# Rotation of the panel-build PSUM banks in the second graph layer, with matching evacuation waits

A Trainium2 kernel in raw Bass, reviewed for correctness before it was run.

## The reference

~~~python
import numpy as np
import jax
import jax.numpy as jnp
def _softmax(x, axis=-1):
    return jax.nn.softmax(x, axis=axis)
def _gelu(x):
    return jax.nn.gelu(x, approximate=True)
def _silu(x):
    return jax.nn.silu(x)
def _sigmoid(x):
    return jax.nn.sigmoid(x)
def _layernorm(x, axis=-1, eps=1e-05):
    m = jnp.mean(x, axis=axis, keepdims=True)
    v = jnp.var(x, axis=axis, keepdims=True)
    return (x - m) / jnp.sqrt(v + eps)
def _scatter_add(tgt, idx, src, axis=0):
    return tgt.at[idx].add(src)
def _segment_sum(src, seg, n):
    return jax.ops.segment_sum(src, seg, n)
kernel_name = 'mk_gnn_resnorm_d2_gnn_r8_e5a633'
def setup_inputs(seed: int=0):
    np.random.seed(seed)
    _w = jnp.asarray
    def _rec_inputs():
        import jax
        import jax.numpy as jnp
        _gk = jax.random.key(seed)
        x = -0.0006008 + 1.001 * jax.random.normal(jax.random.fold_in(_gk, 1), (6250, 256), jnp.float32)
        src = jax.random.randint(jax.random.fold_in(_gk, 2), (100000,), 0, 6250, jnp.int32)
        dst = jnp.minimum((6250 * jax.random.uniform(jax.random.fold_in(_gk, 3), (100000,)) ** 2.0).astype(jnp.int32), 49999)
        _o = jnp.argsort(dst, stable=True)
        src = src[_o]
        dst = dst[_o]
        return (x, src, dst)
    x, src, dst = _rec_inputs()
    def _L0_gnn_setup():
        import jax, jax.numpy as jnp
        import numpy as np
        N_NODES = 1250
        N_EDGES = 40000
        D_IN = 256
        D_OUT = 256
        key = jax.random.key(seed)
        k1, k2, k3, k4 = jax.random.split(key, 4)
        x = jax.random.normal(k1, (N_NODES, D_IN), dtype=jnp.float32)
        edge_index = jax.random.randint(k2, (2, N_EDGES), 0, N_NODES, dtype=jnp.int64)
        weight = jax.random.normal(k3, (2 * D_IN, D_OUT), dtype=jnp.float32) / np.sqrt(2 * D_IN)
        bias = jax.random.normal(k4, (D_OUT,), dtype=jnp.float32)
        return {'x': x, 'edge_index': edge_index, 'weight': weight, 'bias': bias}
    _L0_gnn_all = _L0_gnn_setup()
    _L0_gnn_in = {k: v for k, v in _L0_gnn_all.items() if k in ('weight', 'bias')}
    del _L0_gnn_all
    def _L1_gnn_setup():
        import jax, jax.numpy as jnp
        import numpy as np
        N_NODES = 2048
        N_EDGES = 32768
        D_IN = 256
        D = 256
        H = 512
        E = 64
        TOP_K = 2
        CAP = 1024
        BN_EPS = 1e-05
        def _moe_ff(x, Wg, bg, w1, b1, w2, b2):
            N = x.shape[0]
            logits = x @ Wg + bg
            vals, idx = jax.lax.top_k(logits, TOP_K)
            gates = jax.nn.softmax(vals, axis=-1)
            e_flat = idx.reshape(-1)
            g_flat = gates.reshape(-1)
            tok = jnp.arange(N * TOP_K) // TOP_K
            order = jnp.argsort(e_flat)
            e_s, tok_s, g_s = (e_flat[order], tok[order], g_flat[order])
            counts = jnp.bincount(e_flat, length=E)
            offs = jnp.concatenate([jnp.zeros((1,), counts.dtype), jnp.cumsum(counts)[:-1]])
            rank = jnp.arange(N * TOP_K) - offs[e_s]
            valid = rank < CAP
            slot = jnp.where(valid, e_s * CAP + rank, E * CAP)
            buf = jnp.zeros((E * CAP + 1, D), x.dtype).at[slot].set(x[tok_s])
            h = buf[:E * CAP].reshape(E, CAP, D)
            h1 = jax.nn.gelu(jnp.einsum('ecd,edh->ech', h, w1) + b1[:, None, :], approximate=False)
            h2 = jnp.einsum('ech,ehd->ecd', h1, w2) + b2[:, None, :]
            out_buf = h2.reshape(E * CAP, D)
            y_s = jnp.where(valid[:, None], out_buf[jnp.minimum(slot, E * CAP - 1)], 0.0)
            return jnp.zeros((N, D), x.dtype).at[tok_s].add(g_s[:, None] * y_s)
        def _forward(feats, W_gc, b_gc, W_res, b_res, Wg, bg, w1, b1, w2, b2, gamma, beta, src, dst):
            n = feats.shape[0]
            ones = jnp.ones((src.shape[0],), feats.dtype)
            deg_out = jnp.clip(jax.ops.segment_sum(ones, src, num_segments=n), 1.0)
            deg_in = jnp.clip(jax.ops.segment_sum(ones, dst, num_segments=n), 1.0)
            h = feats * jax.lax.rsqrt(deg_out)[:, None]
            m = jax.ops.segment_sum(h[src], dst, num_segments=n) * jax.lax.rsqrt(deg_in)[:, None]
            gc = m @ W_gc + b_gc
            x = gc + (feats @ W_res + b_res)
            core = _moe_ff(x, Wg, bg, w1, b1, w2, b2)
            y = x + core
            mean = jnp.mean(y, axis=0)
            var = jnp.mean((y - mean) ** 2, axis=0)
            return (y - mean) * jax.lax.rsqrt(var + BN_EPS) * gamma + beta
        key = jax.random.key(seed)
        ks = jax.random.split(key, 16)
        s = lambda d: 1.0 / np.sqrt(d)
        inp = {'feats': jax.random.normal(ks[0], (N_NODES, D_IN), jnp.float32), 'W_gc': jax.random.normal(ks[1], (D_IN, D), jnp.float32) * s(D_IN), 'b_gc': jnp.zeros((D,), jnp.float32), 'W_res': jax.random.normal(ks[2], (D_IN, D), jnp.float32) * s(D_IN), 'b_res': jnp.zeros((D,), jnp.float32), 'Wg': jax.random.normal(ks[3], (D, E), jnp.float32) * s(D), 'bg': jnp.zeros((E,), jnp.float32), 'w1': jax.random.normal(ks[4], (E, D, H), jnp.float32) * s(D), 'b1': jnp.zeros((E, H), jnp.float32), 'w2': jax.random.normal(ks[5], (E, H, D), jnp.float32) * s(H), 'b2': jnp.zeros((E, D), jnp.float32), 'gamma': jnp.ones((D,), jnp.float32), 'beta': jnp.zeros((D,), jnp.float32), 'src': jax.random.randint(ks[6], (N_EDGES,), 0, N_NODES), 'dst': jax.random.randint(ks[7], (N_EDGES,), 0, N_NODES)}
        return inp
    _L1_gnn_all = _L1_gnn_setup()
    _L1_gnn_in = {k: v for k, v in _L1_gnn_all.items() if k in ('W_gc', 'b_gc', 'W_res', 'b_res', 'Wg', 'bg', 'w1', 'b1', 'w2', 'b2', 'gamma', 'beta')}
    del _L1_gnn_all
    return {'x': x, 'src': src, 'dst': dst, 'L0_gnn_weight': _L0_gnn_in['weight'], 'L0_gnn_bias': _L0_gnn_in['bias'], 'L1_gnn_W_gc': _L1_gnn_in['W_gc'], 'L1_gnn_b_gc': _L1_gnn_in['b_gc'], 'L1_gnn_W_res': _L1_gnn_in['W_res'], 'L1_gnn_b_res': _L1_gnn_in['b_res'], 'L1_gnn_Wg': _L1_gnn_in['Wg'], 'L1_gnn_bg': _L1_gnn_in['bg'], 'L1_gnn_w1': _L1_gnn_in['w1'], 'L1_gnn_b1': _L1_gnn_in['b1'], 'L1_gnn_w2': _L1_gnn_in['w2'], 'L1_gnn_b2': _L1_gnn_in['b2'], 'L1_gnn_gamma': _L1_gnn_in['gamma'], 'L1_gnn_beta': _L1_gnn_in['beta']}
def reference(x, src, dst, L0_gnn_weight, L0_gnn_bias, L1_gnn_W_gc, L1_gnn_b_gc, L1_gnn_W_res, L1_gnn_b_res, L1_gnn_Wg, L1_gnn_bg, L1_gnn_w1, L1_gnn_b1, L1_gnn_w2, L1_gnn_b2, L1_gnn_gamma, L1_gnn_beta):
    import jax
    import jax.numpy as jnp
    def _L0_gnn_ref(x, edge_index, weight, bias):
        import jax, jax.numpy as jnp
        import numpy as np
        N_NODES = 1250
        N_EDGES = 40000
        D_IN = 256
        D_OUT = 256
        n = x.shape[0]
        src, dst = (edge_index[0], edge_index[1])
        summed = jax.ops.segment_sum(x[src], dst, num_segments=n)
        deg = jax.ops.segment_sum(jnp.ones_like(src, dtype=x.dtype), dst, num_segments=n)
        agg = summed / jnp.maximum(deg, 1.0)[:, None]
        out = jnp.concatenate([x, agg], axis=-1) @ weight
        out = out / jnp.linalg.norm(out, axis=-1, keepdims=True)
        return out + bias
    def _L1_gnn_ref(feats, W_gc, b_gc, W_res, b_res, Wg, bg, w1, b1, w2, b2, gamma, beta, src, dst):
        import jax, jax.numpy as jnp
        import numpy as np
        N_NODES = 2048
        N_EDGES = 32768
        D_IN = 256
        D = 256
        H = 512
        E = 64
        TOP_K = 2
        CAP = 1024
        BN_EPS = 1e-05
        def _moe_ff(x, Wg, bg, w1, b1, w2, b2):
            N = x.shape[0]
            logits = x @ Wg + bg
            vals, idx = jax.lax.top_k(logits, TOP_K)
            gates = jax.nn.softmax(vals, axis=-1)
            e_flat = idx.reshape(-1)
            g_flat = gates.reshape(-1)
            tok = jnp.arange(N * TOP_K) // TOP_K
            order = jnp.argsort(e_flat)
            e_s, tok_s, g_s = (e_flat[order], tok[order], g_flat[order])
            counts = jnp.bincount(e_flat, length=E)
            offs = jnp.concatenate([jnp.zeros((1,), counts.dtype), jnp.cumsum(counts)[:-1]])
            rank = jnp.arange(N * TOP_K) - offs[e_s]
            valid = rank < CAP
            slot = jnp.where(valid, e_s * CAP + rank, E * CAP)
            buf = jnp.zeros((E * CAP + 1, D), x.dtype).at[slot].set(x[tok_s])
            h = buf[:E * CAP].reshape(E, CAP, D)
            h1 = jax.nn.gelu(jnp.einsum('ecd,edh->ech', h, w1) + b1[:, None, :], approximate=False)
            h2 = jnp.einsum('ech,ehd->ecd', h1, w2) + b2[:, None, :]
            out_buf = h2.reshape(E * CAP, D)
            y_s = jnp.where(valid[:, None], out_buf[jnp.minimum(slot, E * CAP - 1)], 0.0)
            return jnp.zeros((N, D), x.dtype).at[tok_s].add(g_s[:, None] * y_s)
        def _forward(feats, W_gc, b_gc, W_res, b_res, Wg, bg, w1, b1, w2, b2, gamma, beta, src, dst):
            n = feats.shape[0]
            ones = jnp.ones((src.shape[0],), feats.dtype)
            deg_out = jnp.clip(jax.ops.segment_sum(ones, src, num_segments=n), 1.0)
            deg_in = jnp.clip(jax.ops.segment_sum(ones, dst, num_segments=n), 1.0)
            h = feats * jax.lax.rsqrt(deg_out)[:, None]
            m = jax.ops.segment_sum(h[src], dst, num_segments=n) * jax.lax.rsqrt(deg_in)[:, None]
            gc = m @ W_gc + b_gc
            x = gc + (feats @ W_res + b_res)
            core = _moe_ff(x, Wg, bg, w1, b1, w2, b2)
            y = x + core
            mean = jnp.mean(y, axis=0)
            var = jnp.mean((y - mean) ** 2, axis=0)
            return (y - mean) * jax.lax.rsqrt(var + BN_EPS) * gamma + beta
        return _forward(feats, W_gc, b_gc, W_res, b_res, Wg, bg, w1, b1, w2, b2, gamma, beta, src, dst)
    edge_index = jnp.stack([src, dst])
    x = _layernorm(x + _L0_gnn_ref(x, edge_index, L0_gnn_weight, L0_gnn_bias), axis=-1)
    x = _layernorm(x + _L1_gnn_ref(x, L1_gnn_W_gc, L1_gnn_b_gc, L1_gnn_W_res, L1_gnn_b_res, L1_gnn_Wg, L1_gnn_bg, L1_gnn_w1, L1_gnn_b1, L1_gnn_w2, L1_gnn_b2, L1_gnn_gamma, L1_gnn_beta, src, dst), axis=-1)
    return x
_drawn_inputs = setup_inputs
def setup_inputs(seed=0):
    import zlib
    import numpy as np
    out = dict(_drawn_inputs(seed))
    spreads = {'L1_gnn_b_gc': (0.0, 0.1),
     'L1_gnn_b_res': (0.0, 0.1),
     'L1_gnn_bg': (0.0, 0.1),
     'L1_gnn_b1': (0.0, 0.292),
     'L1_gnn_b2': (0.0, 0.1),
     'L1_gnn_gamma': (1.0, 0.2),
     'L1_gnn_beta': (0.0, 0.1)}
    factors = {}
    for name, (base, spread) in spreads.items():
        noise = np.random.default_rng([zlib.crc32(name.encode()), seed]).standard_normal(out[name].shape)
        drawn = base * np.exp(spread * noise) if base else spread * noise
        out[name] = jnp.asarray(drawn.astype(out[name].dtype))
    for name, factor in factors.items():
        out[name] = (out[name] * factor).astype(out[name].dtype)
    return out
~~~

## The kernel before

This version passed the check below.

Parts that the change does not touch are left out, as marked.

~~~python
from contextlib import ExitStack
import concourse.bass as bass
from concourse import mybir
F32 = mybir.dt.float32
BF16 = mybir.dt.bfloat16
I32 = mybir.dt.int32
I16 = mybir.dt.int16
U8 = mybir.dt.uint8
F16 = mybir.dt.float16
U32 = mybir.dt.uint32
ALU = mybir.AluOpType
ACT = mybir.ActivationFunctionType
AX = mybir.AxisListType.X
P = 128
QUAD = 4
ROW = QUAD * P
WIN = 128
GROUP = 8
WINS = GROUP // QUAD
SPAN = 16
PANELS = P // SPAN
SPLIT = 25
PANEL_TILES = ((8, 9), (4, 21), (2, 58))
GROUP_PANELS = ((1, 1, 6), (1, 3, 4), (1, 1, 6), (1, 3, 4), (1, 1, 6), (1, 3, 4), (1, 1, 6), (1, 3, 4), (1, 1, 6),
                (0, 2, 6), (0, 2, 6))
WINDOW = 5
ADDS = 2
SEVEN = 7
PAD = 8191
LN_EPS = 1e-5
BN_EPS = 1e-5
CAP = 1024
BANK_ROWS = 2
NORM_BANKS = 2
RING = 8
AHEAD = 2
PAIR_SLOTS = 4
OVER = 1 << 20
# ... lines 39 to 77 left out
def gnn_kernel(nc, x, src, dst, w0, bias0, w_gc, b_gc, w_res, b_res, w_gate, b_gate,
               w1, b1, w2, b2, gamma, beta, out):
    N, D = x.shape
    EDGES = src.shape[0]
    NE, _, H = w1.shape
    DC = D // P
    HC = H // P
    NT = -(-N // P)
    LAST = N - (NT - 1) * P
    NWIN = -(-EDGES // (2 * GROUP * P)) * 2 * WINS
    ET = QUAD * NWIN
    IT = ET // (2 * GROUP)
    assert IT == NT and NT % 2 == 1 and NT % SEVEN == 0 and D == 2 * P and NE <= P
    TD, groups = dense_plan()
    ST = (ET - TD) // GROUP
    ND = len(groups)
    assert ST * GROUP + TD == ET and WINDOW * (ND + 1) < ST and NT <= ST and ST % 2 == 0
    QROW0 = TD // QUAD
    CODES = SPAN * NT
    HALVES = ((0, SPLIT), (SPLIT, NT))
    SLICES = DC * NT
    units_at = [[] for _ in range(ST)]
    slices_at = [(0, 0, 0)] * ST
    for w, units in enumerate(groups):
        for u, unit in enumerate(units):
            units_at[WINDOW * w + u * WINDOW // len(units)].append((w,) + unit)
        for k in range(WINDOW):
            slices_at[WINDOW * (w + 1) + k] = (w, SLICES * k // WINDOW, SLICES * (k + 1) // WINDOW)
    first_unit, first_panel, first_code = [], [], []
    u = p = 0
    for units in units_at:
        first_unit.append(u)
        first_panel.append(p)
        u += len(units)
        p += sum(last for unit in units for _, _, _, _, last in unit[2])
    NU, NPAN = u, p
    panels_by = [PANELS * (w + 1) for w in range(ND)]
    assert NU * QUAD == TD and NPAN == PANELS * ND
    def panel_adds(st):
        w, k = st // WINDOW - 2, st % WINDOW
        return [(w, ADDS * k + j) for j in range(ADDS)] if 0 <= w < ND and ADDS * k < PANELS else []
    acc_sparse, acc_dense, acc_final = [], [], []
    a = 0
    for L in range(2):
# ... lines 122 to 124 left out
        for st in range(ST + 1):
            if st > 0:
                a += WINS
                acc_sparse[L].append(a)
            a += len(panel_adds(st))
            if len(acc_dense[L]) == st // WINDOW - 2 and st % WINDOW == PANELS // ADDS - 1:
                acc_dense[L].append(a)
        acc_final.append(a)
    hist_first = [sum(WINS + len(units_at[k]) for k in range(st)) for st in range(ST)]
    HU = WINS * ST + NU
    FULL = EDGES // ROW
    REST = EDGES - FULL * ROW
    NG7 = NT // SEVEN
    CH = -(-NWIN // P)
    LASTROWS = NWIN - (CH - 1) * P
    ACCW = NT * P + WIN - 16
    assert ACCW >= N + WIN and ACCW >= NT * P
    ASSIGN = 2 * N
    YROWS = 2 * NT * P
    TURNS = -(-NT // 4)
    SLOTS = NE * CAP
    MAXBLK = NE + ASSIGN // P
    BL = -(-(MAXBLK + 8) // 8) * 8
    h_d = nc.dram_tensor("h_scratch", (NT * P, D), F32).ap()
    x2_d = nc.dram_tensor("x2_scratch", (NT * P, D), F32).ap()
    y_d = nc.dram_tensor("y_scratch", (YROWS, D), F32).ap()
    y01_d = nc.dram_tensor("y01_scratch", (NT * P, D), F32).ap()
    slot_d = nc.dram_tensor("slot_scratch", (SLOTS + P, 1), I32).ap()
    with ExitStack() as ctx:
        def sb(name, shape, dt):
            return ctx.enter_context(nc.sbuf_tensor(name, shape, dt))
        def sem(name):
            return ctx.enter_context(nc.semaphore(name))
        acc = sb("acc", [P, DC, ACCW], F32)
        X = sb("X", [P, NT, D], F32)
        Y = sb("Y", [P, NT, D], F32)
# ... lines 161 to 166 left out
        lohi_t = sb("lohi_t", [P, 4, ET], U8)
        win_row = sb("win_row", [1, NWIN - QROW0 + NPAN], I32)
        gath = sb("gath", [P, 2, GROUP, D], F32)
        onehot = sb("onehot", [P, 2, GROUP, WIN], F32)
        oh_lo = sb("oh_lo", [P, 2, 2, 4, P], BF16)
        oh_hi = sb("oh_hi", [P, 2, 2, 4, NT], BF16)
        xs = sb("xs", [P, D], F32)
# ... lines 174 to 180 left out
        bias_s = sb("bias_s", [P, D], F32)
        bias2_s = sb("bias2_s", [P, D], F32)
        ys = bias2_s
        zero_s = sb("zero_s", [P, D], F32)
        bg_s = sb("bg_s", [P, NE], F32)
        rdeg = sb("rdeg", [P, 6, NT], F32)
        DEG_IN, DEG_OUT, R_IN, RS_IN, RS_OUT, TMP = range(6)
        flag_s = sb("flag_s", [1, 1], I32)
        small = sb("small", [P, 8], F32)
        ones_f = sb("ones_f", [P, P], F32)
        ids_t = sb("ids_t", [P, NT, 2], I32)
        vals_t = sb("vals_t", [P, NT, 2], F32)
        blk_n = sb("blk_n", [1, 1], I32)
        banks = [ctx.enter_context(nc.psum_tensor(f"bank{i}", [P, 512], F32)) for i in range(8)]
        WINB = banks[0:2]
        HISTB = [banks[2][:, NT * k:NT * (k + 1)] for k in range(2)]
        TB, MB = banks[3][:, 0:D], banks[3][:, D:2 * D]
        DB = banks[4:6]
        BB = banks[6:8]
        yflat = Y[:, :, :].rearrange("p t d -> p (t d)")
        panel = yflat.rearrange("p (b h n) -> p b h n", b=2, h=NT)
        codes = [codes3[:, k, :] for k in range(3)] + [
            w0_s[:, DC:2 * DC, :].rearrange("p c n -> p (c n)")[:, 0:CODES // 2].bitcast(BF16)]
        RC = len(codes)
        cols = CH * ROW
        srcI, dstI = (yflat[:, k * cols:(k + 1) * cols].bitcast(I32) for k in range(2))
        srcF, dstF = (yflat[:, k * cols:(k + 1) * cols] for k in range(2, 4))
        srcT, dstT, relT, maskT, hiT, tmpT, srcN, dstN = (
            yflat[:, 4 * cols + k * ET:4 * cols + (k + 1) * ET] for k in range(8))
        rows = yflat[0:1, 4 * cols + 8 * ET:]
        half_min, row_min = rows[:, 0:2 * NWIN], rows[:, 2 * NWIN:3 * NWIN]
        pair_min = rows[:, 3 * NWIN:3 * NWIN + PANEL_TILES[0][1]]
        base_row = rows[:, 3 * NWIN + QUAD * 4:3 * NWIN + QUAD * 4 + ET]
        assert 4 * cols + 8 * ET + 3 * NWIN + QUAD * 4 + ET <= NT * D
        wmin = small[:, 0:2 * CH]
        gflat = gath[:, :, :, :].rearrange("p a k d -> p (a k d)")
        aflat = acc[:, :, :].rearrange("p c n -> p (c n)")
        at = [0]
        def carve(flat, n, pattern=None, dt=F32, **dims):
            a = flat[:, at[0]:at[0] + n]
            at[0] += n
            if dt is not F32:
                a = a.bitcast(dt)
            return a.rearrange(pattern, **dims) if pattern else a
        sums_s = carve(gflat, 2 * D, "p (b c n) -> p b c n", b=2, c=DC)
        blk_e, blk_s, blk_new = (gflat[0:1, 2 * D + k * BL:2 * D + (k + 1) * BL].bitcast(I32) for k in range(3))
# ... lines 227 to 238 left out
        PAIR = 2 * 2 * D
# ... lines 240 to 245 left out
        G = SEVEN
# ... lines 247 to 257 left out
        ids_s = carve(gflat, 4 * G, "p (b t k) -> p b t k", b=2, t=G, dt=I32)
        pick = oh_lo[:, :, :, :, :].rearrange("p a s t n -> p (a s t n)").bitcast(F32)[:, 0:2 * G * NE] \
            .rearrange("p (t k e) -> p t k e", t=G, k=2)
        prod = onehot[:, :, :, :].rearrange("p a k w -> p (a k w)")[:, 0:2 * G * NE] \
# ... lines 262 to 288 left out
        FARW = 448
        NFAR = NT * P // FARW
        assert NFAR * FARW == NT * P and FARW <= 512 and FARW <= GROUP * WIN
        at[0] = GROUP * D
        iota_far = carve(gflat, FARW)
# ... lines 294 to 399 left out
        rows_rooted = sem("rows_rooted")
        norm_known = sem("norm_known")
        out_ready = sem("out_ready")
        out_stored = sem("out_stored")
        def spaced_wait(eng, s, count):
            if isinstance(count, int):
                wait_count(eng, s, count)
            else:
                eng.wait_ge(s, count)
                eng.sem_inc(spacer, 1)
        def parts(tiles):
            if isinstance(tiles[-1], int) and tiles[-1] == NT - 1:
                return [(0, 2, P, 0), (2, 2, P, 1), (4, 2, P, 2), (6, 1, LAST, 3)]
            return [(0, 2, P, 0), (2, 2, P, 1), (4, 3, P, 2)]
        turn_units = [(i, min(4, NT - i)) for i in range(0, NT, 4)]
        pair_units = [(i, min(2, NT - i)) for i in range(0, NT, 2)]
        bank_units = [(i, min(BANK_ROWS, NT - i)) for i in range(0, NT, BANK_ROWS)]
        norm_groups = [bank_units[u:u + NORM_BANKS] for u in range(0, len(bank_units), NORM_BANKS)]
        def tokens(i, n):
            return min(N - P * i, P * n)
        def tile_rows(d, first, n, rows):
            return d[ds(first, n * rows), :].rearrange("(t p) d -> p t d", p=rows)
        def bcast(vec, n=P):
            return vec.rearrange("(a n) -> a n", a=1).to_broadcast([n, vec.shape[0]])
        def load_w2(eng, e, b, cond=None):
            eng.dma_start(w2_s[:, b, :, :], w2[ds(e, 1), :, :].rearrange(
                "a (c p) d -> p (a c) d", p=P), cond=cond).then_inc(w2_full[b], 16)
            eng.dma_start(b2_s[:, b, :], b2[ds(e, 1), :].to_broadcast([P, D]), cond=cond
                         ).then_inc(w2_full[b], 16)
        def weights_of(eng, blk):
            e = eng.value_load(blk_e[0:1, ds(blk, 1)], min_val=0, max_val=NE - 1)
            return e, eng.value_load(blk_new[0:1, ds(blk, 1)], min_val=0, max_val=1) > 0
        block = ctx.enter_context(nc.Block())
        @block.sync
        def _(sp):
            n_full = FULL - (CH - 1) * P
            for vec, t, loaded in ((src, srcI, src_in), (dst, dstI, dst_in)):
# ... lines 437 to 480 left out
            def store_h(_, tiles):
                for first, n, _, k in parts(tiles):
                    sp.wait_ge(h_ready, tiles[first] + n)
                    sp.dma_start(tile_rows(h_d, P * tiles[first], n, P), Y[:, ds(tiles[first], n), :]
                                 ).then_inc(h_stored[k], 16)
            in_sevens(sp, NT, store_h)
# ... lines 487 to 500 left out
            def load_ids(blk, b):
                first = sp.value_load(blk_s[0:1, ds(blk, 1)], min_val=0, max_val=SLOTS)
                sp.dma_start(bids_all[:, ds(blk, 1)], slot_d[ds(first, P), :]).then_inc(bid_full[b], 16)
            def load_w1(e, b, cond=None):
                sp.dma_start(w1_s[:, b, :, :], w1[ds(e, 1), :, :].rearrange(
                    "a (c p) h -> p (a c) h", p=P), cond=cond).then_inc(w1_full[b], 16)
                sp.dma_start(b1r_s[0:HC, b, :], b1[ds(e, 1), :].rearrange(
                    "a (c p) -> (a c) p", p=P), cond=cond).then_inc(w1_full[b], 16)
            load_ids(0, 0)
# ... lines 510 to 543 left out
            for g, units in enumerate(norm_groups):
# ... lines 545 to 547 left out
                sp.dma_start(tile_rows(out, P * i, n, rows), X[0:rows, i:i + n, :]).then_inc(out_stored, 16)
            sp.wait_ge(out_stored, 16 * len(norm_groups))
        @block.gpsimd
        def _(pool):
# ... lines 552 to 598 left out
            def stage(_, tiles):
                for i in tiles:
                    pool.tensor_tensor(X[:, ds(i, 1), :], X[:, ds(i, 1), :], bias_s[:, :].unsqueeze(1), ALU.add
                                       ).then_inc(x_biased, 1)
                if len(tiles) == 2:
                    spaced_wait(pool, sums_mm, tiles[1] - 1)
                    pool.tensor_copy(sums_s[:, 1, :, :], acc[:, :, ds(P * tiles[1], P)]).then_inc(sums_staged[1], 1)
# ... lines 606 to 629 left out
            def store_slots(_, groups):
                for b, g in enumerate(groups):
                    spaced_wait(pool, slots_ready, g + 1)
                    for t in range(G):
                        rows = LAST if isinstance(g, int) and G * g + t == NT - 1 else P
                        for k in range(2):
                            pool.indirect_dma_start(
# ... lines 637 to 666 left out
        def _(act):
            for n, t in enumerate((srcT, srcT, dstT, dstT)):
# ... lines 669 to 671 left out
                act.activation(t[:, c * ROW:c * ROW + QUAD * m].rearrange("p (q h) -> p q h", h=QUAD),
                               banks[4 + n][:, :].rearrange("p (h q) -> p q h", h=QUAD)[:, 0:m, :],
                               ACT.Copy).then_inc(tabs_done, 1)
            def copy_xs(L, i):
                wait_count(act, x_turned, NT * L + i)
                act.activation(xs[:, :], X[:, i, :], ACT.Copy).then_inc(xs_ready, 1)
            def turned_x(L, i):
                act.wait_ge(x_turned, NT * L + i + 1)
                act.activation(xT[:, :, :], TB[:, 0:D].rearrange("p (c n) -> p c n", c=DC),
                               ACT.Copy).then_inc(xT_ready, 1)
            def keep_panels(st):
                n = first_panel[st]
                code = QUAD * first_unit[st]
                for w, _, unit_parts in units_at[st]:
                    for slot, _, tiles, _, last in unit_parts:
                        code += tiles
                        if last:
                            act.wait_ge(code_done, code)
                            wait_count(act, dense_done, w - 1)
                            for k, (h0, h1) in enumerate(HALVES):
                                act.activation(panel[:, w % 2, h0:h1, SPAN * slot:SPAN * (slot + 1)],
                                               BB[k][:, 0:SPAN * (h1 - h0)].rearrange("p (h n) -> p h n", n=SPAN),
                                               ACT.Copy).then_inc(evac_done, 1)
                            n += 1
            act.wait_ge(x_in[0], 16)
            copy_xs(0, 0)
            act.wait_ge(fill_set, 2)
            for st in range(ST):
                if st < NT:
                    act.dma_start(y_d[2 * P * st:2 * P * (st + 1), :].rearrange("(p r) d -> p r d", p=P),
                                  zero_s[:, :].unsqueeze(1).to_broadcast([P, 2, D])).then_inc(y_cleared, 16)
                keep_panels(st)
                if st < NT:
                    turned_x(0, st)
                    if st + 1 < NT:
                        if (st + 1) % SEVEN == 0:
                            act.wait_ge(x_in[(st + 1) // SEVEN], 32 if st + 1 == NT - SEVEN else 16)
                        copy_xs(0, st + 1)
                    act.wait_ge(prep_mm, st + 1)
                    wait_count(act, ys_stored, 16 * st)
                    act.activation(ys[:, :], MB[:, 0:D], ACT.Copy).then_inc(prep_done, 1)
            act.wait_ge(deg_ready, 1)
            act.activation(rdeg[:, RS_IN, :], rdeg[:, R_IN, :], ACT.Sqrt)
            act.activation(rdeg[:, RS_OUT, :], rdeg[:, TMP, :], ACT.Sqrt).then_inc(sqrt_done, 1)
            act.wait_ge(sums_final, 1)
            def stage_first(i):
                spaced_wait(act, sums_mm, i - 1)
                act.activation(sums_s[:, 0, :, :], acc[:, :, ds(P * i, P)], ACT.Copy
                               ).then_inc(sums_staged[0], 1)
            def square(_, tiles):
                if len(tiles) == 2:
                    stage_first(tiles[0] + 2)
                for b, i in enumerate(tiles):
# ... lines 725 to 728 left out
            def squares_of(s, groups):
                n = G * len(groups)
                for q in range(0, n, 2):
                    square(q, [2 * G * s + t for t in (q, q + 1) if t < n])
# ... lines 733 to 739 left out
            def scale_h(group, tiles):
                for b, i in enumerate(tiles):
                    spaced_wait(act, x1_ready, i + 1)
                    act.activation(Y[:, ds(i, 1), :].rearrange("p a d -> p (a d)"), X[:, ds(i, 1), :].rearrange("p a d -> p (a d)"), ACT.Copy,
                                   scale=rdeg[:, RS_OUT, ds(i, 1)]).then_inc(h_ready, 1)
            in_sevens(act, NT, scale_h)
# ... lines 746 to 750 left out
            def stage_sums(tiles):
                for b, i in enumerate(tiles):
                    spaced_wait(act, sums_mm, NT + i - 1)
                    act.activation(sums_s[:, b, :, :], acc[:, :, ds(P * i, P)], ACT.Copy
                                   ).then_inc(sums_staged[b], 1)
            def keep_x2(tiles):
                for b, i in enumerate(tiles):
                    act.wait_ge(x2_turned, i + 1)
                    act.activation(x2T[:, b, :, :], banks[2 + b][:, 0:D].rearrange("p (c n) -> p c n", c=DC),
                                   ACT.Copy).then_inc(x2T_ready, 1)
                for b, i in enumerate(tiles):
                    spaced_wait(act, x2_ready, i + 1)
                    act.activation(Y[:, ds(i, 1), :].rearrange("p a d -> p (a d)"), x2_s[:, b, :], ACT.Copy
                                   ).then_inc(x2_kept, 1)
                ahead = [i + 4 for i in tiles]
# ... lines 766 to 816 left out
            def norm_rows(g):
# ... lines 818 to 824 left out
                last.then_inc(out_ready, 1)
            last_group = len(norm_groups) - 1
            for g in range(3):
                affine(g)
# ... lines 829 to 836 left out
        def _(pe):
# ... lines 838 to 861 left out
            def sums(L, st):
# ... lines 863 to 867 left out
                for k in range(GROUP):
                    q, t = k // QUAD, k % QUAD
                    pe.wait_ge(gath_full[half * GROUP + k], 16 * (g // 2 + 1))
                    for c in range(DC):
                        last = pe.matmul(WINB[half][:, (q * DC + c) * WIN:(q * DC + c + 1) * WIN],
                                         gath[:, half, k, c * P:(c + 1) * P], onehot[:, half, k, :],
                                         start=(t == 0 and c == 0), stop=(t == QUAD - 1), skip_group_check=True)
                    if k % 2 == 1:
                        last.then_inc(pairs_done, 1)
            def degrees(e):
                b = e % 2
                for t in range(QUAD):
                    for s in range(2):
                        last = pe.matmul(HISTB[s], oh_lo[:, b, s, t, :], oh_hi[:, b, s, t, :],
                                         start=(e + s + t == 0), stop=(e == HU - 1 and t == QUAD - 1),
                                         skip_group_check=True)
                last.then_inc(hist_done, 1)
            def dense(L, st, a, b):
                w, lo, hi = slices_at[st]
                for j in range(max(a, lo), min(b, hi)):
                    c, h = j // NT, j % NT
                    if j == 0:
                        pe.wait_ge(evac_done, 2 * (NPAN * L + panels_by[w]))
                        if w > 1:
                            pe.wait_ge(acc_step, acc_dense[L][w - 2])
                        if L == 0 and w == 0:
                            for k in range(SEVEN):
                                pe.wait_ge(x_in[k], 16 if k < SEVEN - 1 else 32)
                    last = pe.matmul(DB[w % 2][:, c * P:(c + 1) * P], X[:, h, c * P:(c + 1) * P], panel[:, w % 2, h, :],
                                     start=(h == 0), stop=(h == NT - 1))
                    if j == SLICES - 1:
                        last.then_inc(dense_done, 1)
            def build(L, n, p, e, part):
                _, offset, tiles, first, last_part = part
                for k in range(tiles):
                    t = offset + k
                    pe.wait_ge(code_ready, n + t + 1)
                    if k == 0 and first and p > 0:
                        pe.wait_ge(evac_done, 2 * p - 1)
                    start, stop = first and k == 0, last_part and k == tiles - 1
                    code = codes[(n + t) % RC]
                    (a0, a1), (b0, b1) = HALVES
                    pe.matmul(BB[0][:, 0:SPAN * (a1 - a0)], oh_lo[:, e % 2, 0, t, :], code[:, SPAN * a0:SPAN * a1],
                              start=start, stop=stop)
                    if k == 0 and first and p > 0:
                        pe.wait_ge(evac_done, 2 * p)
                    pe.matmul(BB[1][:, 0:SPAN * (b1 - b0)], oh_lo[:, e % 2, 0, t, :], code[:, SPAN * b0:SPAN * b1],
                              start=start, stop=stop).then_inc(code_done, 1)
            def turn_x(L, i):
                pe.wait_ge(xs_ready, NT * L + i + 1)
                wait_count(pe, prep_done, NT * L + i)
                for c in range(DC):
                    last = pe.transpose(TB[:, c * P:(c + 1) * P], xs[:, c * P:(c + 1) * P], ident[:, :])
                last.then_inc(x_turned, 1)
            def prep(L, i):
                pe.wait_ge(xT_ready, NT * L + i + 1)
                for c in range(DC):
                    last = pe.matmul(MB[:, 0:D], xT[:, c, :], w0_s[:, c, :], start=(c == 0), stop=(c == DC - 1))
                last.then_inc(prep_mm, 1)
            def step(L, st):
                e = hist_first[st] if L == 0 else HU + first_unit[st]
                if L == 0:
                    pe.wait_ge(hist_ready, e + 1)
                    degrees(e)
                    e += 1
                n = TD * L + QUAD * first_unit[st]
                p = NPAN * L + first_panel[st]
                lo, hi = slices_at[st][1:]
                chunks = 1 + sum(len(unit[2]) for unit in units_at[st])
                k = 1
                dense(L, st, lo, lo + (hi - lo) // chunks)
                for _, _, unit_parts in units_at[st]:
                    pe.wait_ge(hist_ready, e + 1)
                    for part in unit_parts:
                        build(L, n, p, e, part)
                        p += part[4]
                        dense(L, st, lo + (hi - lo) * k // chunks, lo + (hi - lo) * (k + 1) // chunks)
                        k += 1
# ... lines 946 to 971 left out
            def product(L, w, c0):
                def body(pair, tiles):
                    for b, i in enumerate(tiles):
# ... lines 975 to 979 left out
                        last.then_inc(sums_mm, 1)
                return body
            far_sums(0)
            pe.wait_ge(sums_final, 1)
# ... lines 984 to 1118 left out
        def _(dve):
# ... lines 1120 to 1125 left out
            A_T, B_T, C_T = (m * n for m, n in PANEL_TILES)
# ... lines 1127 to 1171 left out
            v.tensor_copy(rel_t[:, :], relT[:, TD:ET])
            v.tensor_scalar(maskT[:, 0:TD], relT[:, 0:TD], float(SPAN), None, ALU.is_ge)
            link(v.tensor_scalar(maskT[:, TD:ET], relT[:, TD:ET], float(WIN), None, ALU.is_ge))
            link(v.tensor_copy(tmpT[:, 0:TD], hiT[:, 0:TD].bitcast(I32)))
            link(v.scalar_tensor_tensor(code_t[:, :], tmpT[:, 0:TD], float(SPAN), relT[:, 0:TD], ALU.mult, ALU.add))
            link(v.scalar_tensor_tensor(code_t[:, :], maskT[:, 0:TD], float(PAD), code_t[:, :], ALU.mult, ALU.add))
            v.scalar_tensor_tensor(relT, dstT, 1.0, maskT, ALU.add, ALU.mult)
# ... lines 1179 to 1202 left out
            def degree_one_hots(e, t):
                wait_count(dve, hist_done, e - 1)
                for s in range(2):
                    for o, io, w, part in ((oh_lo, iota_lo, P, 0), (oh_hi, iota_hi, NT, 1)):
                        last = v.tensor_tensor(
                            o[:, e % 2, s, :, :], io[:, :].unsqueeze(1).to_broadcast([P, QUAD, w]),
                            lohi_t[:, 2 * s + part, t:t + QUAD].unsqueeze(2).to_broadcast([P, QUAD, w]),
                            ALU.is_equal)
                last.then_inc(hist_ready, 1)
            def src_one_hots(u, t):
# ... lines 1213 to 1215 left out
                else:
                    dve.wait_ge(code_done, TD + QUAD * (u - 1))
                v.tensor_tensor(oh_lo[:, e % 2, 0, :, :], iota_lo[:, :].unsqueeze(1).to_broadcast([P, QUAD, P]),
                                lohi_t[:, 0, t:t + QUAD].unsqueeze(2).to_broadcast([P, QUAD, P]), ALU.is_equal
                                ).then_inc(hist_ready, 1)
# ... lines 1221 to 1227 left out
            def add_windows(L, st):
                dve.wait_ge(pairs_done, GROUP // 2 * (ST * L + st + 1))
                first = [dve.value_load(win_row[0:1, WINS * st + q:WINS * st + q + 1], min_val=0, max_val=N - 1)
                         for q in range(WINS)]
                for q in range(WINS):
                    dve.wait_ge(acc_step, added[0])
                    a = acc[:, :, bass.ds(first[q], WIN)]
                    v.tensor_tensor(a, a, WINB[st % 2][:, q * DC * WIN:(q + 1) * DC * WIN].rearrange(
                        "p (c w) -> p c w", c=DC), ALU.add).then_inc(acc_step, 1)
                    added[0] += 1
            def panel_row(t):
                at_row = NWIN - QROW0
                for m, n in PANEL_TILES:
                    if t < m * n:
                        return at_row + t // m
                    t -= m * n
                    at_row += n
            def first_tile(w, slot):
                return [t + part[1] for t, unit_parts in groups[w] for part in unit_parts
                        if part[0] == slot and part[3]][0]
            def add_panels(L, st):
                rows = [panel_row(first_tile(w, slot)) for w, slot in panel_adds(st)]
                first = [dve.value_load(win_row[0:1, r:r + 1], min_val=0, max_val=N - 1) for r in rows]
                for (w, slot), at_dst in zip(panel_adds(st), first):
                    dve.wait_ge(dense_done, ND * L + w + 1)
                    dve.wait_ge(acc_step, added[0])
                    a = acc[:, :, bass.ds(at_dst, SPAN)]
                    v.tensor_tensor(a, a, DB[w % 2][:, 0:DC * P].rearrange("p (c n) -> p c n", c=DC)
                                    [:, :, SPAN * slot:SPAN * (slot + 1)], ALU.add).then_inc(acc_step, 1)
                    added[0] += 1
            def keep_panel(L, w, part, code):
                dve.wait_ge(code_done, code)
                wait_count(dve, dense_done, ND * L + w - 1)
                slot = part[0]
                for k, (h0, h1) in enumerate(HALVES):
                    v.tensor_tensor(panel[:, w % 2, h0:h1, SPAN * slot:SPAN * (slot + 1)],
                                    BB[k][:, 0:SPAN * (h1 - h0)].rearrange("p (h n) -> p h n", n=SPAN),
                                    rdeg[:, RS_OUT, h0:h1].unsqueeze(2).to_broadcast([P, h1 - h0, SPAN]),
                                    ALU.mult).then_inc(evac_done, 1)
            def step0(st):
                e = hist_first[st]
                u = first_unit[st]
                degree_one_hots(e, TD + GROUP * st)
                for _, t, _ in units_at[st][0:1]:
                    code_one_hots(0, u, t)
                one_hots(0, st)
                for _, t, _ in units_at[st][0:1]:
                    degree_one_hots(e + 1, t)
                if st > 0:
                    add_windows(0, st - 1)
                add_panels(0, st)
                for _, t, _ in units_at[st][1:]:
                    code_one_hots(0, u + 1, t)
                    degree_one_hots(e + 2, t)
                degree_one_hots(e + 1 + len(units_at[st]), TD + GROUP * st + QUAD)
            added[0] += 1
            for st in range(ST):
# ... lines 1285 to 1308 left out
            dve.wait_ge(hist_done, HU)
            v.tensor_scalar(rdeg[:, DEG_IN, :], HISTB[1], 1.0, None, ALU.max)
            link(v.tensor_scalar(rdeg[:, DEG_OUT, :], HISTB[0], 1.0, None, ALU.max))
            v.reciprocal(rdeg[:, R_IN, :], rdeg[:, DEG_IN, :])
            link(v.reciprocal(rdeg[:, TMP, :], rdeg[:, DEG_OUT, :]))
# ... lines 1314 to 1336 left out
            def combine_and_finish(s, groups):
                n = G * len(groups)
                for q in range(0, n, 2):
                    combine(q, [2 * G * s + t for t in (q, q + 1) if t < n])
                    if not (isinstance(s, int) and s == 0):
                        if q == 0:
                            norms(s - 1, 2 * G)
# ... lines 1344 to 1363 left out
                link(v.scalar_tensor_tensor(row_t[:, NMR, :], row_t[:, SUM, :], -0.5, row_t[:, RSTD, :],
                                            ALU.mult, ALU.mult))
            row_norm(2)
            def norm_x(_, tiles):
                for b, i in enumerate(tiles):
                    xi = X[:, ds(i, 1), :].rearrange("p a d -> p (a d)")
                    v.tensor_scalar(xi, xi, row_t[:, RSTD, ds(i, 1)], row_t[:, NMR, ds(i, 1)], ALU.mult, ALU.add
                                    ).then_inc(x1_ready, 1)
            in_sevens(dve, NT, norm_x)
            dve.wait_ge(bias1_in, 32)
            link(v.tensor_tensor(bias_s[:, :], bias_s[:, :], bias2_s[:, :], ALU.add))
            def add_bias(i):
                dve.wait_ge(prep_mm, NT + i + 1)
                dve.wait_ge(ys_stored, 16 * (NT + i))
                v.tensor_tensor(ys[:, :], MB[:, 0:D], bias_s[:, :], ALU.add).then_inc(prep_done, 1)
            def step1(st):
                u = first_unit[st]
                code = TD + QUAD * u
                for k, (w, t, unit_parts) in enumerate(units_at[st]):
                    src_one_hots(u + k, t)
                    code_one_hots(1, u + k, t)
                    if k == 0:
                        one_hots(1, st)
                        if st > 0:
                            add_windows(1, st - 1)
                            if st <= NT:
                                add_bias(st - 1)
                        else:
                            for j in range(4):
                                dve.wait_ge(h_stored[j], 16 * (NG7 if j < 3 else 1))
                        add_panels(1, st)
                    for part in unit_parts:
                        code += part[2]
                        if part[4]:
                            keep_panel(1, w, part, code)
                if not units_at[st]:
                    one_hots(1, st)
                    add_windows(1, st - 1)
                    add_panels(1, st)
            dve.wait_ge(sums_mm, NT)
            added[0] += 1
            for st in range(ST):
                step1(st)
            add_windows(1, ST - 1)
            far_windows(1)
            dve.wait_ge(route_const, 9)
            dve.wait_ge(y_back, 32 * SEVEN)
            STEPS = 13
            def make_x2(tiles):
                for b, i in enumerate(tiles):
                    dve.wait_ge(sums_mm, NT + i + 1)
                    wait_count(dve, x2_turned, i - 1)
                    wait_count(dve, x2_kept, i - 1)
# ... lines 1417 to 1422 left out
            def choose(g, half):
# ... lines 1424 to 1427 left out
                for t in range(G):
                    last = v.max(top8[:, t, :], logit[:, t, :])
                step(g, 2, last, spaced=True)
                for t in range(G):
                    last = v.max_index(top8i[:, t, :], top8[:, t, :], logit[:, t, :])
                step(g, 3, last)
            def mark(g):
# ... lines 1435 to 1438 left out
                v.tensor_copy(vals_t[:, ds(G * g, G), :], top8[:, :, 0:2])
                if isinstance(g, int) and g == NG7 - 1:
                    v.tensor_tensor(both[:, 0:G - 1, :], pick[:, 0:G - 1, 0, :], pick[:, 0:G - 1, 1, :], ALU.add)
                    step(g, 6, v.memset(both[:, G - 1, :], 0.0))
# ... lines 1443 to 1464 left out
            def route(s, groups):
                n = G * len(groups)
                for q in range(0, n, 2):
                    make_x2([2 * G * s + t for t in (q, q + 1) if t < n])
                    if not (isinstance(s, int) and s == 0):
                        if q == 0:
                            choose(2 * s - 1, 1)
# ... lines 1472 to 1479 left out
                    if q == G + 5:
                        place(s, 2 * s, 0)
                if len(groups) == 1:
                    choose(2 * s, 0)
                    mark(2 * s)
# ... lines 1485 to 1622 left out
_INS = ['x', 'src', 'dst', 'L0_gnn_weight', 'L0_gnn_bias', 'L1_gnn_W_gc', 'L1_gnn_b_gc', 'L1_gnn_W_res',
        'L1_gnn_b_res', 'L1_gnn_Wg', 'L1_gnn_bg', 'L1_gnn_w1', 'L1_gnn_b1', 'L1_gnn_w2', 'L1_gnn_b2',
        'L1_gnn_gamma', 'L1_gnn_beta']
_OUTS = [((6250, 256), 'float32')]
def kernel(**inputs):
# ... lines 1628 to 1633 left out
    for name in _INS:
        a = _np.ascontiguousarray(inputs[name])
        arrays[f"in_{name}_dram"] = a
        args.append(nc.dram_tensor(f"in_{name}_dram", a.shape, _mybir.dt.from_np(a.dtype), kind="ExternalInput").ap())
    for i, (shape, dtype) in enumerate(_OUTS):
        dt = _mybir.dt.from_np(_np.dtype(dtype))
        args.append(nc.dram_tensor(f"out_{i}_dram", shape, dt, kind="ExternalOutput").ap())
# ... lines 1641 to 1645 left out
~~~

## The change

The dense path builds each panel in two PSUM halves, and an engine then copies both halves into `panel`. The first layer keeps its pair of banks 6 and 7. In the second layer the degree histogram is finished, so bank 2 joins the pair and the halves rotate over three banks. The tensor engine can then start the next panel before the vector engine has emptied both halves of the one before, and the `evac_done` waits are relaxed to match.

~~~diff
--- before.py
+++ after.py
@@ -195,9 +195,9 @@
         WINB = banks[0:2]
         HISTB = [banks[2][:, NT * k:NT * (k + 1)] for k in range(2)]
         TB, MB = banks[3][:, 0:D], banks[3][:, D:2 * D]
         DB = banks[4:6]
-        BB = banks[6:8]
+        BB = [[banks[k] for k in ks] for ks in ((6, 7), (6, 7, 2))]
         yflat = Y[:, :, :].rearrange("p t d -> p (t d)")
         panel = yflat.rearrange("p (b h n) -> p b h n", b=2, h=NT)
         codes = [codes3[:, k, :] for k in range(3)] + [
             w0_s[:, DC:2 * DC, :].rearrange("p c n -> p (c n)")[:, 0:CODES // 2].bitcast(BF16)]
@@ -414,8 +414,10 @@
         turn_units = [(i, min(4, NT - i)) for i in range(0, NT, 4)]
         pair_units = [(i, min(2, NT - i)) for i in range(0, NT, 2)]
         bank_units = [(i, min(BANK_ROWS, NT - i)) for i in range(0, NT, BANK_ROWS)]
         norm_groups = [bank_units[u:u + NORM_BANKS] for u in range(0, len(bank_units), NORM_BANKS)]
+        def half_bank(L, p, k):
+            return BB[L][(2 * p + k) % len(BB[L])]
         def tokens(i, n):
             return min(N - P * i, P * n)
         def tile_rows(d, first, n, rows):
             return d[ds(first, n * rows), :].rearrange("(t p) d -> p t d", p=rows)
@@ -689,10 +691,10 @@
                             act.wait_ge(code_done, code)
                             wait_count(act, dense_done, w - 1)
                             for k, (h0, h1) in enumerate(HALVES):
                                 act.activation(panel[:, w % 2, h0:h1, SPAN * slot:SPAN * (slot + 1)],
-                                               BB[k][:, 0:SPAN * (h1 - h0)].rearrange("p (h n) -> p h n", n=SPAN),
-                                               ACT.Copy).then_inc(evac_done, 1)
+                                               half_bank(0, n, k)[:, 0:SPAN * (h1 - h0)]
+                                               .rearrange("p (h n) -> p h n", n=SPAN), ACT.Copy).then_inc(evac_done, 1)
                             n += 1
             act.wait_ge(x_in[0], 16)
             copy_xs(0, 0)
             act.wait_ge(fill_set, 2)
@@ -901,18 +903,19 @@
                 _, offset, tiles, first, last_part = part
                 for k in range(tiles):
                     t = offset + k
                     pe.wait_ge(code_ready, n + t + 1)
-                    if k == 0 and first and p > 0:
-                        pe.wait_ge(evac_done, 2 * p - 1)
+                    halves_free = [max(2 * p + h + 1 - len(BB[L]), 2 * NPAN * L) for h in range(2)]
+                    if k == 0 and first:
+                        wait_count(pe, evac_done, halves_free[0])
                     start, stop = first and k == 0, last_part and k == tiles - 1
                     code = codes[(n + t) % RC]
                     (a0, a1), (b0, b1) = HALVES
-                    pe.matmul(BB[0][:, 0:SPAN * (a1 - a0)], oh_lo[:, e % 2, 0, t, :], code[:, SPAN * a0:SPAN * a1],
+                    pe.matmul(half_bank(L, p, 0)[:, 0:SPAN * (a1 - a0)], oh_lo[:, e % 2, 0, t, :], code[:, SPAN * a0:SPAN * a1],
                               start=start, stop=stop)
-                    if k == 0 and first and p > 0:
-                        pe.wait_ge(evac_done, 2 * p)
-                    pe.matmul(BB[1][:, 0:SPAN * (b1 - b0)], oh_lo[:, e % 2, 0, t, :], code[:, SPAN * b0:SPAN * b1],
+                    if k == 0 and first:
+                        wait_count(pe, evac_done, halves_free[1])
+                    pe.matmul(half_bank(L, p, 1)[:, 0:SPAN * (b1 - b0)], oh_lo[:, e % 2, 0, t, :], code[:, SPAN * b0:SPAN * b1],
                               start=start, stop=stop).then_inc(code_done, 1)
             def turn_x(L, i):
                 pe.wait_ge(xs_ready, NT * L + i + 1)
                 wait_count(pe, prep_done, NT * L + i)
@@ -1254,15 +1257,15 @@
                     a = acc[:, :, bass.ds(at_dst, SPAN)]
                     v.tensor_tensor(a, a, DB[w % 2][:, 0:DC * P].rearrange("p (c n) -> p c n", c=DC)
                                     [:, :, SPAN * slot:SPAN * (slot + 1)], ALU.add).then_inc(acc_step, 1)
                     added[0] += 1
-            def keep_panel(L, w, part, code):
+            def keep_panel(L, w, part, code, p):
                 dve.wait_ge(code_done, code)
                 wait_count(dve, dense_done, ND * L + w - 1)
                 slot = part[0]
                 for k, (h0, h1) in enumerate(HALVES):
                     v.tensor_tensor(panel[:, w % 2, h0:h1, SPAN * slot:SPAN * (slot + 1)],
-                                    BB[k][:, 0:SPAN * (h1 - h0)].rearrange("p (h n) -> p h n", n=SPAN),
+                                    half_bank(L, p, k)[:, 0:SPAN * (h1 - h0)].rearrange("p (h n) -> p h n", n=SPAN),
                                     rdeg[:, RS_OUT, h0:h1].unsqueeze(2).to_broadcast([P, h1 - h0, SPAN]),
                                     ALU.mult).then_inc(evac_done, 1)
             def step0(st):
                 e = hist_first[st]
@@ -1378,8 +1381,9 @@
                 v.tensor_tensor(ys[:, :], MB[:, 0:D], bias_s[:, :], ALU.add).then_inc(prep_done, 1)
             def step1(st):
                 u = first_unit[st]
                 code = TD + QUAD * u
+                p = NPAN + first_panel[st]
                 for k, (w, t, unit_parts) in enumerate(units_at[st]):
                     src_one_hots(u + k, t)
                     code_one_hots(1, u + k, t)
                     if k == 0:
@@ -1394,9 +1398,10 @@
                         add_panels(1, st)
                     for part in unit_parts:
                         code += part[2]
                         if part[4]:
-                            keep_panel(1, w, part, code)
+                            keep_panel(1, w, part, code, p)
+                            p += 1
                 if not units_at[st]:
                     one_hots(1, st)
                     add_windows(1, st - 1)
                     add_panels(1, st)
~~~

## The check

The check is the build for the chip, then a run in the instruction-level simulator with its race detector on. The run must end, and the outputs must be finite and agree with the reference within bounds. The ways it can end:

A. it passes
B. a data race: two accesses to the same memory (SBUF, PSUM or DRAM) that nothing orders, a PSUM bank conflict among them
C. a semaphore race: a wait that different increments can meet, or an increment or clear that is not ordered with a wait and can change what the wait sees
D. deadlock or hang: instructions wait on each other for ever, whether the build finds the cycle, the simulator stops, or the run times out
E. NaN or inf turns up in an output or on the way
F. wrong values: finite, but they differ from the reference by more than the check allows
G. a read of memory that was never written or still holds another tile's data, or an access out of bounds
H. the build refuses the kernel: no space, an operand or instruction that the hardware rules do not allow, or a check of the builder such as low-precision accumulation
I. the chip stops the program with an error

## The review, before the run

Constants: `NWIN` = 196, `ET` = 784, `TD` = 72+84+116 = 272, `ST` = 64, `ND` = 11, `NPAN` = 88. `evac_done` therefore stands at 176 after layer 0 and 352 after layer 1.

**Bank reuse in layer 1 (most at risk).** Global half s = 2p+k goes to `BB[L][s % 3]`, whose previous user is s−3. That half has been emptied once `evac_done` reaches s−2. The code waits for `2 * p + h + 1 - len(BB[L])` = s−2, which is exact.
- s=176 takes bank 2, s=177 bank 6, s=178 bank 7. All three wait for 176, the first two through the clamp `2 * NPAN * L`, so every layer 0 half has been copied out.
- s=179 returns to bank 2 and waits for 177, which is the copy of s=176.
- While PE fills one bank, DVE reads another, so there is no bank collision.

**Layer 0.** `(2p+k) % 2` = k, and the waits are 2p−1 and 2p as before. For p=0 they are 0 and 0. Other calls pass `wait_count` zero or negative counts, such as `w - 1`, so it must skip those. ACT's `n` starts at `first_panel[st]` and rises once per closed panel, matching PE.

**Agreement on p between PE and DVE.** PE starts from `NPAN * L + first_panel[st]` and does `p += part[4]`. DVE starts from `NPAN + first_panel[st]` and adds 1 after each `part[4]`. An eight-tile panel that spans two units or two steps keeps its p on both sides, because only last parts are counted. The old code had one bank pair, so panels already could not interleave.

**Bank 2 before layer 1.** `HISTB` is written only under `L == 0`. DVE reads it after `dve.wait_ge(hist_done, HU)`, long before `step1`. The first layer 1 build waits for `code_ready` and `hist_ready`, which DVE raises inside `step1`. The reads therefore precede the new writes. Any DVE read of a layer 0 product is ordered the same way.

**Bank 2 after layer 1.** `keep_x2` reads `banks[2 + b]`, which PE fills after the layer. The last `dense` group (w=10, steps 55 to 59) waits for `2 * (NPAN * L + panels_by[w])` = 352. All copies out of bank 2 are finished before PE goes on.

**Bank 2 during layer 1.** Windows use banks 0 and 1, `TB`/`MB` bank 3, `DB` banks 4 and 5. No visible user of bank 2 remains.

**Accumulation bits.** Per the Trainium skill's PSUM page, a starting matmul clears the bits of its whole bank. Each half has a bank to itself until it is copied out, so a start cannot disturb another open group. Widths are 16·25 = 400 and 16·24 = 384, both under 512. Each half is read over exactly the columns it wrote, so stale columns in bank 2 are never used.

**Semaphores.** ACT makes increments 1 to 176 and DVE 177 to 352. DVE cannot begin its share until PE has passed the 176 wait and raised `code_done`. No wait can be met by the wrong engine's increment.

**Deadlock.** Every changed wait is equal or weaker, apart from the first half of layer 1 (176 instead of 175). PE already waited for 176 in layer 0's last `dense`. DVE's waits are unchanged.

**Other buffers.** `oh_lo` is protected by `hist_done` and, in layer 1, `code_done`, the code ring by `code_done`, `panel` by `dense_done` and the dense wait. None relied on the tighter PE wait. Arithmetic and tile order are unchanged.

**Least trust.** `BB` is now a list of lists, and the bodies of `far_sums` and `product` are not shown. A leftover `BB[c][:, ...]` there would stop the build, and a hidden use of bank 2 inside the layer 1 steps would be a race. All visible uses were converted, and `keep_panel`'s only visible caller passes the new argument.

Chances: A 88%, B 4%, C 1%, D 1%, E 0.5%, F 2%, G 0.5%, H 2.5%, I 0.5%.

Forecast: A.

## The result

The version passed the check. It also gave the right result on a Trainium2 chip.

## An earlier try

An earlier version of this change failed with a data race:

~~~text
PsumBankConflict: PSUM bank conflict (core 0): DVE READ(bank4) and the earlier PE WRITE(bank4) both use PSUM bank 4, partitions 0-31, and nothing orders them: the earlier instruction is PE instruction #717 and engine DVE is only synchronized with PE instructions through #687. Two engines may not access one 2048-byte PSUM bank within the same 32-partition quadrant at the same time, reads included and whether or not their bytes overlap (here partitions 0-127 on PE and 0-127 on DVE): the bank is one single-ported RAM per partition and the hardware does not arbitrate. On trn2 the NEFF runs to completion and NRT reports TRAINIUM_NC_ERROR_TYPE_PSUM_COLLISION (NRT_EXEC_COMPLETED_WITH_ERR, code 1004), a colliding read can return corrupted data and a colliding Activation or DVE write is mostly dropped; measured for every pairing of a PE write, an Activation read or write and a DVE read or write in one block, clean across quadrants and across banks. Order the two with a semaphore wait, or put them on different banks. (neuron-cc's scheduler fences such pairs, in a pass concourse does not run; Tile serializes the accesses to each PSUM bank.)
[cut]
~~~

From that version to this one:

~~~diff
--- before.py
+++ after.py
@@ -189,20 +189,20 @@
         small = sb("small", [P, 8], F32)
         ones_f = sb("ones_f", [P, P], F32)
         ids_t = sb("ids_t", [P, NT, 2], I32)
         vals_t = sb("vals_t", [P, NT, 2], F32)
         blk_n = sb("blk_n", [1, 1], I32)
         banks = [ctx.enter_context(nc.psum_tensor(f"bank{i}", [P, 512], F32)) for i in range(8)]
         WINB = banks[0:2]
         HISTB = [banks[2][:, NT * k:NT * (k + 1)] for k in range(2)]
         TB, MB = banks[3][:, 0:D], banks[3][:, D:2 * D]
-        DB = [banks[4][:, DC * P * k:DC * P * (k + 1)] for k in range(2)]
-        BB = [[banks[k] for k in ks] for ks in ((6, 7, 5), (6, 7, 5, 2))]
+        DB = banks[4:6]
+        BB = [[banks[k] for k in ks] for ks in ((6, 7), (6, 7, 2))]
         yflat = Y[:, :, :].rearrange("p t d -> p (t d)")
         panel = yflat.rearrange("p (b h n) -> p b h n", b=2, h=NT)
         codes = [codes3[:, k, :] for k in range(3)] + [
             w0_s[:, DC:2 * DC, :].rearrange("p c n -> p (c n)")[:, 0:CODES // 2].bitcast(BF16)]
         RC = len(codes)
         cols = CH * ROW
         srcI, dstI = (yflat[:, k * cols:(k + 1) * cols].bitcast(I32) for k in range(2))
         srcF, dstF = (yflat[:, k * cols:(k + 1) * cols] for k in range(2, 4))
         srcT, dstT, relT, maskT, hiT, tmpT, srcN, dstN = (
~~~

## Why

In layer 1 the changed waits let a panel half be written while the two halves before it are not yet copied out, where the old waits allowed one. It holds because the bank index on both engines and the wait on PE come from the same numbering.

**Reuse distance.** Number the halves s = 2p+k. `half_bank` returns `BB[L][(2 * p + k) % len(BB[L])]`, so in layer 1 the previous user of a bank is s−3. That half is empty once `evac_done` reaches s−2, and `max(2 * p + h + 1 - len(BB[L]), 2 * NPAN * L)` is s−2 above the clamp.
- Half 179 returns to bank 2, which half 176 used, and waits for 177, the count that copying half 176 produces.
- Had the formula used 4 with three banks, half 179 would have waited for 176. That wait would then no longer cover DVE's read of bank 2. Whether `code_ready` would still hold PE back depends on how the panels share units, which the lines left out decide (not run).

**The layer boundary.** Layer 0 ends with halves 174 in bank 6 and 175 in bank 7. Layer 1 starts with 176 in bank 2, 177 in bank 6 and 178 in bank 7, all waiting for 176. Without the clamp, 177 would wait for 175 and 178 for 176, which is still enough. PE also waits for 176 in the last layer 0 `dense` group. So the clamp is a safeguard, not what the result hangs on.

**Same p on PE and DVE.** PE starts from `NPAN * L + first_panel[st]`, and DVE from `p = NPAN + first_panel[st]`. Both advance only on a closing part. The `NPAN` term matters, because 176 % 3 is 2. Without it DVE would look for the first half in bank 6 while PE wrote bank 2 (not run).

**Bank 2 before and after.** The printed call of `degrees`, which writes `HISTB`, stands under `L == 0`; part of `step` is left out. DVE reads it after `dve.wait_ge(hist_done, HU)`, and only later, in `step1`, raises `hist_ready` to the count HU + 1 that the first layer 1 build waits for. At the other end, the last `dense` group waits for `evac_done` of 2·(88+88) = 352. DVE has therefore emptied bank 2 before `keep_x2` uses `banks[2 + b]`.

**The earlier try.** It had `DB = [banks[4][:, DC * P * k:DC * P * (k + 1)] for k in range(2)]`, which freed bank 5 for the rotation by packing both dense accumulators into bank 4. Their columns are disjoint (0–255 and 256–511), but the bank is the unit of conflict.

Group w's products run in steps 5(w+1) to 5(w+1)+4. `panel_adds` takes group w = `st // WINDOW - 2`, so its adds run in steps 5(w+2) to 5(w+2)+3. PE is then building group w+1 in the other accumulator.

`dense_done` orders DVE after its own group. The wait on `acc_dense[L][w - 2]` orders PE only two groups back. Neither wait orders group w+1's writes against group w's reads, and the tool reported an unordered pair in bank 4: "engine DVE is only synchronized with PE instructions through #687". `DB = banks[4:6]` puts the two groups in separate banks, for which those two waits are enough within a layer.

**Not settled.** No run varies the three-bank rotation, its waits or the clamp alone. The tool names no source line, so that its DVE read is the one in `add_panels` is inferred from the visible code. No run isolates the layer 0 part of the earlier rotation, and no timing is shown.

## On a chip

The version also gave the right result on a Trainium2 chip, as the result above states. By the skill's PSUM page, a collision near the edge of the overlap window can give wrong data without an error, so one good run alone would not prove the ordering; that rests on the waits in the code and the race detector's pass. Nothing shown covers repeated runs or other inputs.

## The review in hindsight

The forecast was right. The deciding step was numbering the halves globally and checking that the code waits for "s−2, which is exact", then carrying the numbers over the layer boundary at 176 to 179 and out to 352.

One point was left unexplained, though the change does not touch it: the dense accumulators got only "`DB` banks 4 and 5". That line treats them as occupants to be kept clear of bank 2. It does not say why two banks are needed there, namely that DVE adds group w from one while PE builds group w+1 in the other.

The earlier try failed at this point. The step ranges from `slices_at` and `panel_adds`, together with `acc_dense[L][w - 2]`, would have closed it. Since the change leaves `DB` as it was in the passing version, the gap did not affect the forecast.

## What to carry to other kernels

When accumulators rotate over n PSUM banks, number every use globally, and check that the writer waits for the copy-out of use s−n and that the reader computes the same index, layer offset included. Where n changes or a bank had another use before, look up that bank's last user instead of relying on s−n. When a bank is to be freed by packing two buffers into one, check whether one engine accesses one buffer while another engine accesses the other, reads included. Disjoint columns do not help, because the conflict is per bank and 32-partition quadrant, and waits that suit a two-bank ping-pong can leave that pair unordered.
